# A change to a kernel

A Trainium2 kernel in raw Bass. Each change is traced through the code before it is run; then its result is given, and at the end why.

## The inputs

The reference program's inputs, by name, type and shape:

~~~text
x: float32 [16, 56, 128]
ctx_1024: float32 [16, 1500, 128]
L0_attn_Wqk_t: float32 [128, 128]
L0_attn_Wv_t: float32 [128, 128]
L0_attn_Wo_t: float32 [128, 128]
L0_attn_tau_t: float32 [16, 1, 1]
L0_attn_Wqk_c: float32 [128, 128]
L0_attn_Wv_c: float32 [128, 128]
L0_attn_Wo_c: float32 [128, 128]
L0_attn_tau_c: float32 [8, 1, 1]
L0_attn_ln1_w: float32 [128]
L0_attn_ln1_b: float32 [128]
L0_attn_ln2_w: float32 [128]
L0_attn_ln2_b: float32 [128]
L0_attn_gamma1: float32 [128]
L0_attn_gamma2: float32 [128]
L0_xattn_wq: float32 [128, 128]
L0_xattn_bq: float32 [128]
L0_xattn_wk: float32 [128, 128]
L0_xattn_bk: float32 [128]
L0_xattn_wv: float32 [128, 128]
L0_xattn_bv: float32 [128]
L0_xattn_wo: float32 [128, 128]
L0_xattn_bo: float32 [128]
L0_ffn_gate_w: float32 [8, 128]
L0_ffn_wg: float32 [8, 512, 128]
L0_ffn_wu: float32 [8, 512, 128]
L0_ffn_wd: float32 [8, 128, 512]
~~~

## The kernel

This version passes the check below. Parts that the changes do not touch are left out, as marked.

~~~python
from contextlib import ExitStack
import numpy as np
import concourse.bass as bass
from concourse import mybir
F32 = mybir.dt.float32
F32R = mybir.dt.float32r
ALU = mybir.AluOpType
ACT = mybir.ActivationFunctionType
AX = mybir.AxisListType
B, N, D, S = 16, 56, 128, 1500
H, DH = 16, 8
CH, CD = 8, 16
E, I = 8, 512
EPS = 1e-5
PAIRS = B // 2
PITCH = 64
HQ = H * N
HALF = HQ // 2
KT, KR = 12, S // 12
# ... lines 20 to 23 left out
GH = 4
GROUPS = H // GH
SHIFT_ROW = 3 * GH * DH
BLOCK = 32
BLOCKS = D // BLOCK
OFF_BLOCK = 1e30
TILE = 256
EXTRA = (2 * B * N - 1) // TILE
REGION = -(-B * N // TILE) * TILE
BLANK = E * REGION
# ... lines 34 to 40 stand in the diff
ROWS = ["gamma1", "gamma2", "bv", "bo"]
COLS = ["ln1_w", "ln1_b", "ln2_w", "ln2_b", "bq", "bk", "tau_t", "tau_c"]
class Steps:
    def __init__(self, engine, sem):
        self.engine, self.sem, self.n = engine, sem, 0
    def mark(self, instruction):
        instruction.then_inc(self.sem, 1)
        self.n += 1
    def wait(self):
        self.engine.wait_ge(self.sem, self.n)
    def again(self, engine):
        self.engine = engine
        return self
def shape_constants():
    row = np.arange(128)
    ident = np.eye(128)
    head = (row[:, None] // DH == np.arange(H)[None, :]) * 1.0
    den = (row[:, None] == 32 * (row[None, :] // 32) + 16) * 1.0
    quarter = (row[:, None] // DH % 4 == np.arange(4)[None, :]) * 1.0
    block = np.where(row[:, None] % BLOCK // CD == np.arange(BLOCK)[None, :] // CD, 0.0, OFF_BLOCK)
# ... lines 61 to 67 stand in the diff
    parts = {"ident": ident, "den": den, "block": block,
             "ones": np.ones((128, 128)), "head": head, "quarter": quarter, "before": before, "valid": valid, "lower": lower,
             "ids": ids, "pads": pads, "expert": expert}
    at, lots, n = {}, [], 0
    for name, a in parts.items():
        at[name] = (n, a.shape[1])
        lots.append(a.astype(np.float32))
        n += a.shape[1]
    return np.concatenate(lots, axis=1), at
def build(nc, x_in, ctx_in, mats_in, rows_in, cols_in, gate_in, consts_in, const_at, wgu_in, wd_in, slots_in, out):
    ctx = ExitStack()
    with ctx:
        def sb(name, shape, dt=F32):
            return ctx.enter_context(nc.sbuf_tensor(name, shape, dt))
        def sem(name):
# ... lines 83 to 88 stand in the diff
        cols = sb("cols", [128, len(COLS)])
        gate = sb("gate", [128, E])
        consts = sb("consts", [128, consts_in.shape[1]])
        MAT = {n: mats[:, k, :] for k, n in enumerate(MATS[S1_MATS:])}
        ROW = {n: rows[:, k, :] for k, n in enumerate(ROWS)}
        COL = {n: cols[:, k:k + 1] for k, n in enumerate(COLS)}
        C = {n: consts[:, a:a + w] for n, (a, w) in const_at.items()}
# ... lines 96 to 111 left out
        slots_cleared = sem("slots_cleared")
# ... lines 113 to 127 left out
        def take_moments(step, src):
            step.mark(take_stats(src, range(PAIRS)))
            step.wait()
            join_stats(range(PAIRS))
        def layernorm(dve, step, number, src, dst, ready):
            take_moments(step, src)
            dve.wait_ge(rstd_ready, number + 1)
            normed(dst, src, rstd, ready)
        def power(pool, number, dst, factor, added, pairs=slice(0, PAIRS)):
            nc.gpsimd.tensor_scalar(dst[:, pairs], moments[:, pairs, 1], factor, added, ALU.mult, ALU.add
                                    ).then_inc(eps_added, 1)
            pool.wait_ge(eps_added, number + 2)
            nc.gpsimd.tensor_tensor(dst[:, pairs], dst[:, pairs], minus_half[:, pairs], ALU.pow).then_inc(rstd_ready, 1)
        def layernorm_power(pool, number, pairs=slice(0, PAIRS)):
            pool.wait_ge(moments_ready, number)
# ... lines 143 to 152 left out
        def later(n, first):
            return not isinstance(n, int) or n >= first
# ... lines 155 to 158 left out
        max_turn = sb("max_turn", [128, 2, 128])
# ... lines 160 to 170 left out
        pv_done = sem("pv_done")
        cleared = sem("cleared")
        MISC = PS[:, 7, :]
# ... lines 174 to 177 left out
        def project_keys(pe, b, j, u, c, bank=MISC):
# ... lines 179 to 182 left out
        def project_values(pe, b, j, u, c, bank=MISC):
# ... lines 184 to 190 left out
        def read_keys(act, b, j, u, c, bank=MISC):
# ... lines 192 to 198 left out
            nc.scalar.activation(k_hi[:, j, k], bank[:, 0:KW], ACT.Identity, bias=COL["bk"]).then_inc(k_hi_ready, 1)
            nc.scalar.activation(k_full[:, k], bank[:, 0:KW], ACT.Identity, bias=COL["bk"]).then_inc(k_ready, 1)
# ... lines 201 to 208 left out
        def read_values(dve, b, j, c, bank=MISC):
            dve.wait_ge(v_projected, KC * b + c + 1)
            if c == 0 and later(b, 2):
                dve.wait_ge(pv_done, KT * (b - 1))
            nc.vector.tensor_tensor(
# ... lines 214 to 216 left out
                .broadcast_to([KR, 4, H // 2, 2 * DH]), ALU.add).then_inc(v_ready, 1)
# ... lines 218 to 222 left out
        with s1:
# ... lines 224 to 300 left out
            QUARTER_MASK = C["quarter"].unsqueeze(2).broadcast_to([128, GH, N])
            with nc.Block() as block:
                @block.sync
                def _(sp):
                    sp.dma_start(X[:, :, :], x_in).then_inc(x_loaded, 16)
# ... lines 306 to 310 left out
                    sp.dma_start(gate[:, :], gate_in).then_inc(weights_loaded, 16)
                    load_ctx(sp, 0, 0)
                    load_ctx(sp, 1, 1)
                    sp.dma_start(slots.rearrange("(p a) c -> p (a c)", p=128), slots_in.rearrange("(p a) c -> p (a c)", p=128)
                                 ).then_inc(slots_cleared, 16)
                @block.gpsimd
                def _(pool):
                    nc.gpsimd.memset(minus_half[:, :], -0.5).then_inc(eps_added, 1)
                    nc.gpsimd.memset(max_turn[:, :, :], 0.0)
# ... lines 320 to 325 left out
                    def blocks(p, j):
                        if later(p, 2):
                            pool.wait_ge(logits_done, p - 1)
                        if later(p, 2):
# ... lines 330 to 355 left out
                    nc.gpsimd.memset(gram_left[PITCH // 2:PITCH, :, :], 0.0).then_inc(left_filled, 1)
# ... lines 357 to 451 left out
                def _(dve):
# ... lines 453 to 494 left out
                    def normalise(p, j):
                        dve.wait_ge(exp_ready, p + 1)
                        tile = by_head(probs[:, p % PROBS, :])
                        nc.vector.tensor_reduce(out=row_sum[:, j, :], in_=tile, axis=AX.X, op=ALU.add).then_inc(sum_done, 1)
# ... lines 499 to 515 left out
                    for p in range(PAIRS):
# ... lines 517 to 522 left out
                        if p + 2 == PAIRS:
# ... lines 524 to 527 left out
                            step.wait()
                            join_stats(range(FRONT_PAIRS))
                    def norm_tokens(number, pairs):
                        dve.wait_ge(rstd_ready, number + 1)
# ... lines 532 to 542 left out
                    step.wait()
# ... lines 544 to 556 left out
                    def shift_gram(c):
# ... lines 558 to 562 left out
                        step.wait()
                        step.mark(nc.vector.tensor_reduce(out=least, in_=part, axis=AX.X, op=ALU.min))
                        step.wait()
                        nc.vector.tensor_tensor(part, part, least.unsqueeze(2).broadcast_to(half_of), ALU.subtract
                                                ).then_inc(gram_shift, 1)
                    def weights_of(c):
# ... lines 569 to 571 left out
                        step.wait()
                        step.mark(nc.vector.reciprocal(total, total))
                        step.wait()
# ... lines 575 to 591 left out
                    step.wait()
# ... lines 593 to 600 left out
                def _(pe):
                    def turn_tokens(number, c):
                        pe.wait_ge(y_ready, 2 * number + c + 1)
                        for p in range(4):
                            last = nc.tensor.transpose(PS[:, c, 128 * p:128 * p + 128], Y[:, 4 * c + p, :], C["ident"])
# ... lines 606 to 770 left out
        def load_expert(sp, e, j, gate_up, down):
            sp.dma_start(gate_up, wgu_in[bass.ds(e, 1), :, :].rearrange("a p n -> p (a n)")
                         ).then_inc(gate_up_loaded[j], 16)
            sp.dma_start(down, wd_in[bass.ds(e, 1), :, :, :].rearrange("a p t n -> p (a t) n")
# ... lines 775 to 778 left out
        with s2, s3:
# ... lines 780 to 786 stand in the diff
            HALF_ROWS = HALF_TILES[0].stop
# ... lines 788 to 799 left out
            def bank_turns():
                bank_of, uses = {}, 0
                for t in range(KT):
                    first, second, third = max_chunks(t)
                    before = [("max", n) for n in first]
                    for name, slots in (("key", KEY_SLOTS), ("value", VALUE_SLOTS), ("out", [OUT_SLOT]), ("turn", TURN_SLOTS)):
                        if t in slots:
                            before.append((name, slots.index(t)))
# ... lines 808 to 812 left out
            BANK_OF = bank_turns()
            def bank(name, n):
# ... lines 815 to 822 stand in the diff
            k_stack = sb2("k_stack", [SHIFT_ROW + 1, 2, GROUPS, S], F32R)
# ... lines 824 to 831 left out
            neg_rows = sb2("neg_rows", [HALF_ROWS, 2, 2, 128], F32R)
# ... lines 833 to 835 left out
            TILES, ROWS_RING = E + EXTRA, 4
            HP = PAIRS // 2
            s2.close()
            def sb3(name, shape, dt=F32):
                return s3.enter_context(nc.sbuf_tensor(name, shape, dt))
# ... lines 841 to 859 left out
            begin = sb3("begin", [128, E])
            end = sb3("end", [128, E])
            base = sb3("base", [128, E])
            inside = sb3("inside", [128, EXTRA, E])
            below = sb3("below", [128, EXTRA, E])
            place = sb3("place", [128, EXTRA, E])
            number = sb3("number", [128, 2, EXTRA])
            table = sb3("table", [128, 2, EXTRA], U32)
            more_gate_up = sb3("more_gate_up", [128, 2 * I])
            more_down = sb3("more_down", [128, IT, D])
            tokens = sb3("tokens", [128, ROWS_RING, 2, WIDTH])
            tokensT = sb3("tokensT", [128, 2, TILE])
# ... lines 872 to 877 stand in the diff
            y3_ready = sem("y3_ready")
# ... lines 879 to 887 left out
            rows_doubled = sem("rows_doubled")
# ... lines 889 to 895 stand in the diff
            gate_done = sem("gate_done")
            gated_ready = sem("gated_ready")
            up_done = sem("up_done")
# ... lines 899 to 905 stand in the diff
            ROUTE_BANK, COUNT_BANK = FREE
            ROUTED = [slice(0, PAIRS - 1), slice(PAIRS - 1, PAIRS)]
# ... lines 908 to 925 left out
            max_turned = sem("max_turned")
            rows_ready = sem("rows_ready")
# ... lines 928 to 937 left out
            x2_ready = sem("x2_ready")
# ... lines 939 to 948 left out
            with nc.Block() as block:
                @block.sync
                def _(sp):
                    def load_stack(b, j):
                        if isinstance(b, int) and b < 2:
                            sp.wait_ge(k_lo_ready, KC * (b + 1))
                        else:
                            sp.wait_ge(s_done, KT * (b - 1))
# ... lines 957 to 966 left out
                    def load_shift(b, j, a):
                        sp.wait_ge(rows_ready, 2 * b + a + 1)
                        for r, t in enumerate(range(HALF_TILES[a].start, HALF_TILES[a].stop)):
                            sp.dma_start(q_stack[SHIFT_ROW:SHIFT_ROW + 1, j, 128 * t:128 * t + 128].bitcast(F32),
                                         neg_rows[r:r + 1, j, a, :].bitcast(F32)).then_inc(shift_loaded[j], 16)
# ... lines 972 to 975 left out
                    sp.dma_start(k_stack[SHIFT_ROW:SHIFT_ROW + 1, :, :, :].rearrange("p j g k -> p (j g) k").bitcast(F32),
                                 ones_row.unsqueeze(1).broadcast_to([1, 2 * GROUPS, S])).then_inc(ones_loaded, 16)
# ... lines 978 to 983 left out
                    def period(b, j, u):
# ... lines 985 to 992 left out
                        if isinstance(b, int) and b == B - 3:
                            sp.wait_ge(k_projected, KC * B)
# ... lines 995 to 1010 stand in the diff
                        sp.wait_ge(down_done, 2 * (n - 2))
                        load_expert(sp, e, n % 3, GATE_UP[n % 3], DOWN[n % 3])
                    sp.wait_ge(placed, 16 * 2 * PAIRS)
                    for n in range(ROWS_RING - 1):
                        load_tokens(n, n * REGION)
                    for n in range(3, E):
                        load_weights(n, n)
                        load_tokens(n, n * REGION)
                    sp.wait_ge(table_ready, 1)
                    for x in range(EXTRA):
                        e = sp.value_load(table[0:1, 0, x:x + 1], min_val=0, max_val=E - 1)
# ... lines 1022 to 1027 stand in the diff
                    pool.wait_ge(rstd_ready, 5)
                    nc.gpsimd.memset(ones_row, 1.0).then_inc(ones_ready, 1)
                    pool.wait_ge(ones_ready, 1)
                    nc.gpsimd.memset(heads_out2[:, :, :, N:PITCH], 0.0).then_inc(pads_cleared, 1)
                    pool.wait_ge(pads_cleared, 1)
                    layernorm_power(pool, 5, slice(1, PAIRS))
# ... lines 1034 to 1045 left out
                    def stack_queries(b, j):
                        lay = [SHIFT_ROW, GROUPS, GH, N]
# ... lines 1048 to 1070 left out
                    nc.gpsimd.tensor_tensor(X[:, :, :], X[:, :, :], ROW["bo"].unsqueeze(1).broadcast_to([128, PAIRS, D]),
                                            ALU.add).then_inc(o_scaled, 1)
                    def period(b, j, u):
                        if exists(b + 1, B):
                            if later(b, 1):
                                pool.wait_ge(s_done, KT * b)
# ... lines 1077 to 1083 left out
                        if isinstance(b, int) and b == 0:
# ... lines 1085 to 1093 stand in the diff
                                    slot_rows[:, k, p, :], None).then_inc(placed, 16)
                    layernorm_power(pool, 6, slice(0, PAIRS - 1))
                    pool.wait_ge(y3_ready, 2)
                    pool.wait_ge(s_done, KT * (B - 1))
                    nc.gpsimd.tensor_copy(slot_rows[:, 1, 0:PAIRS - 1, 0:D], slot_rows[:, 0, 0:PAIRS - 1, 0:D]
# ... lines 1099 to 1119 stand in the diff
                        act.wait_ge(y2_turned, c + 1)
                        nc.scalar.copy(dst, src).then_inc(y2_copied, 1)
                    nc.scalar.copy(wk_hi[:, :], MAT["wk"]).then_inc(wk_split, 1)
                    read_keys(act, 1, 1, 0, 0, FIRST_KEY_BANKS[0])
                    copy_y2(0, T[:, 0:2 * PITCH], PS[:, 1, 0:2 * PITCH])
# ... lines 1125 to 1127 left out
                    for p in range(1, PAIRS):
                        last = nc.scalar.activation(Y2[:, p, :], X[:, p, :], ACT.Identity, bias=mean_shift[:, p:p + 1],
# ... lines 1130 to 1132 left out
                    for c, part in enumerate(REST):
                        copy_y2(c + 1, T[:, part], PS[:, 6:8, :].rearrange("p a n -> p (a n)")[:, part])
                    for c, part in enumerate(REST):
# ... lines 1136 to 1140 left out
                    def negate_rows(b, j, u, a):
                        if a == 0 and later(b, 2):
# ... lines 1143 to 1149 stand in the diff
                            act.wait_ge(pv_done, KT * b + t - RING + 1)
                        nc.scalar.activation(P[:, t % RING, :].rearrange("p (a n) -> p a n", a=2),
                                             PS[0:KR, 2 * (t % 2):2 * (t % 2) + 2, 0:HALF], ACT.Exp).then_inc(p_ready, 1)
                    def copy_sums(b):
                        act.wait_ge(pv_done, KT * (b + 1))
# ... lines 1155 to 1162 left out
                    def period(b, j, u):
                        for t in range(KT):
# ... lines 1165 to 1170 left out
                            if exists(b + 1, B) and t in TURN_SLOTS:
                                negate_rows(b + 1, 1 - j, u if j == 0 else u + 1, TURN_SLOTS.index(t))
                            if t == SUMS_SLOT and later(b, 1):
# ... lines 1174 to 1179 left out
                        nc.scalar.activation(gated[:, n % 2, 2 * q:2 * q + 2, :], PS[:, q, :].rearrange("p (t n) -> p t n", t=2),
                                             ACT.Silu).then_inc(gated_ready, 1)
# ... lines 1182 to 1188 stand in the diff
                    copy_sums(B - 1)
# ... lines 1190 to 1192 left out
                    nc.scalar.activation(gated[:, 1, 0, 0:1], C["ones"][:, 0:1], ACT.Silu)
                    for n in range(TILES):
# ... lines 1195 to 1198 left out
                    weigh_results(TILES - 1)
                @block.vector
                def _(dve):
                    step = steps_of["dve"].again(dve)
                    step.mark(take_stats(X, range(1)))
                    step.wait()
# ... lines 1205 to 1210 left out
                    step.wait()
                    join_stats(range(1, PAIRS))
                    first = slice(0, 2 * PITCH)
# ... lines 1214 to 1216 left out
                    step.wait()
                    step.mark(nc.vector.tensor_copy(q_hi[:, first], q_all[:, first]))
                    step.wait()
                    for a in range(2):
                        heads = slice(H // 2 * a, H // 2 * a + H // 2)
                        lay = [128, H // 2, N]
# ... lines 1223 to 1233 left out
                    def join_max(b, a):
                        tiles = HALF_TILES[a]
                        dve.wait_ge(max_taken, QT7 * KC * b + tiles.stop * KC)
                        if later(b, 1):
                            dve.wait_ge(max_turned, 2 * b)
                        nc.vector.tensor_reduce(out=max_turn[:, a, 0:tiles.stop - tiles.start], in_=chunk_max[:, tiles, :],
                                                axis=AX.X, op=ALU.max).then_inc(max_ready, 1)
# ... lines 1241 to 1258 left out
                    def residual(u):
                        dve.wait_ge(out_done, u + 1)
                        nc.vector.tensor_tensor(X[:, bass.ds(u, 1), :], X[:, bass.ds(u, 1), :],
                                                OUT2.unsqueeze(1), ALU.add).then_inc(x2_ready, 1)
                    def norm_stats(pairs):
                        step.mark(take_stats(X, pairs))
                        step.wait()
# ... lines 1266 to 1271 left out
                    def copy_turned(g):
                        pairs = NORM_GROUPS[g][1]
# ... lines 1274 to 1276 left out
                    def route(c):
                        pairs = ROUTED[c]
# ... lines 1279 to 1286 left out
                        step.wait()
# ... lines 1288 to 1293 left out
                        step.wait()
                        before = C["before"].rearrange("p (e f) -> p e f", e=E).unsqueeze(1).broadcast_to(all_pairs)
                        step.mark(nc.vector.tensor_tensor(tie, tie, before, ALU.mult))
                        step.wait()
                        step.mark(nc.vector.tensor_tensor(beat, beat, tie, ALU.add))
                        step.wait()
                        step.mark(nc.vector.tensor_reduce(out=rank[:, pairs, :], in_=beat, axis=AX.X, op=ALU.add))
                        step.wait()
                        last = nc.vector.tensor_scalar(either[:, pairs, :], rank[:, pairs, :], 2.0, C["valid"], ALU.is_lt, ALU.mult)
                        if c == 0:
                            step.mark(nc.vector.tensor_scalar(so_far[:, 0, :], C["expert"], REGION / 128, None, ALU.mult))
                            for p in range(1, PAIRS):
                                step.wait()
                                last = nc.vector.tensor_tensor(so_far[:, p, :], so_far[:, p - 1, :], either[:, p - 1, :], ALU.add)
                                step.mark(last) if p + 1 < PAIRS else last.then_inc(choice_ready, 1)
# ... lines 1309 to 1314 left out
                        step.wait()
# ... lines 1316 to 1319 left out
                        step.wait()
                        step.mark(nc.vector.tensor_reduce(out=share[:, :, pairs], in_=shares[:, :, pairs, :], axis=AX.X, op=ALU.add))
                        step.wait()
                        step.mark(nc.vector.tensor_tensor(share_sum[:, pairs], share[:, 0, pairs], share[:, 1, pairs], ALU.add))
                        step.wait()
                        step.mark(nc.vector.tensor_scalar(share_sum[:, pairs], share_sum[:, pairs], 1e-30, None, ALU.max))
                        step.wait()
                        step.mark(nc.vector.reciprocal(share_sum[:, pairs], share_sum[:, pairs]))
                        step.wait()
# ... lines 1329 to 1334 left out
                        step.wait()
# ... lines 1336 to 1338 left out
                        step.wait()
                        nc.vector.tensor_tensor(slot_index[:, :, pairs], spot[:, :, pairs],
                                                C["pads"].rearrange("p (k a) -> p k a", k=2)[:, :, pairs], ALU.add
                                                ).then_inc(slots_ready, 1)
                    def plan_extras():
                        region = C["expert"]
                        step.mark(nc.vector.scalar_tensor_tensor(count[:, :], region, -float(REGION), count[:, :], ALU.mult, ALU.add))
                        step.wait()
                        step.mark(nc.vector.tensor_scalar(more[:, :], count[:, :], float(TILE), None, ALU.is_gt))
                        for m in range(2, REGION // TILE):
                            step.wait()
                            step.mark(nc.vector.scalar_tensor_tensor(more[:, :], count[:, :], float(m * TILE), more[:, :],
                                                                     ALU.is_gt, ALU.add))
                        step.wait()
                        before = C["before"].rearrange("p (e f) -> p e f", e=E)
                        step.mark(nc.vector.tensor_tensor(more_before[:, :, :], before, more[:, :].unsqueeze(1).broadcast_to([128, E, E]),
                                                          ALU.mult))
                        step.wait()
                        step.mark(nc.vector.tensor_reduce(out=begin[:, :], in_=more_before[:, :, :], axis=AX.X, op=ALU.add))
                        step.wait()
                        nc.vector.tensor_tensor(end[:, :], begin[:, :], more[:, :], ALU.add)
                        step.mark(nc.vector.tensor_scalar(base[:, :], region, float(REGION), float(TILE - BLANK), ALU.mult, ALU.add))
                        step.wait()
                        step.mark(nc.vector.scalar_tensor_tensor(base[:, :], begin[:, :], -float(TILE), base[:, :], ALU.mult, ALU.add))
                        lay = [128, EXTRA, E]
                        turn = C["expert"][:, 0:EXTRA].unsqueeze(2).broadcast_to(lay)
                        nc.vector.tensor_tensor(inside[:, :, :], turn, begin[:, :].unsqueeze(1).broadcast_to(lay), ALU.is_ge)
                        step.mark(nc.vector.tensor_tensor(below[:, :, :], turn, end[:, :].unsqueeze(1).broadcast_to(lay), ALU.is_lt))
                        step.wait()
                        nc.vector.tensor_tensor(inside[:, :, :], inside[:, :, :], below[:, :, :], ALU.mult)
                        step.mark(nc.vector.scalar_tensor_tensor(place[:, :, :], turn, float(TILE),
                                                                 base[:, :].unsqueeze(1).broadcast_to(lay), ALU.mult, ALU.add))
                        step.wait()
                        nc.vector.tensor_tensor(below[:, :, :], inside[:, :, :], region.unsqueeze(1).broadcast_to(lay), ALU.mult)
                        step.mark(nc.vector.tensor_tensor(place[:, :, :], place[:, :, :], inside[:, :, :], ALU.mult))
                        step.wait()
                        nc.vector.tensor_reduce(out=number[:, 0, :], in_=below[:, :, :], axis=AX.X, op=ALU.add)
                        step.mark(nc.vector.tensor_reduce(out=number[:, 1, :], in_=place[:, :, :], axis=AX.X, op=ALU.add))
                        step.wait()
                        nc.vector.tensor_scalar(table[:, 0, :], number[:, 0, :], 0.0, None, ALU.add)
                        nc.vector.tensor_scalar(table[:, 1, :], number[:, 1, :], float(BLANK), None, ALU.add).then_inc(table_ready, 1)
                    def last_period(t):
# ... lines 1381 to 1387 stand in the diff
                    dve.wait_ge(wk_split, 1)
# ... lines 1389 to 1391 left out
                    def period(b, j, u):
                        for t in range(KT):
                            first, second, third = max_chunks(t)
                            mb, mj = max_batch(b, j, t)
                            if exists(mb, B):
                                take_chunks(mb, mj, first)
                            if exists(b + 1, B) and t in VALUE_SLOTS:
# ... lines 1399 to 1410 left out
                            if isinstance(b, int) and b == B - 2 and t == OUT_SLOT:
                                dve.wait_ge(x2_ready, PAIRS - 1)
# ... lines 1413 to 1423 left out
                    dve.wait_ge(x2_ready, PAIRS)
# ... lines 1425 to 1429 left out
                    def copy_tokens(n):
# ... lines 1431 to 1433 left out
                        nc.vector.tensor_copy(tokensT[:, n % 2, :], PS[:, 4 + n % 2, 0:TILE]).then_inc(tokens_copied, 1)
# ... lines 1435 to 1443 left out
                    for n in range(TILES):
                        if n + 1 < TILES:
                            copy_tokens(n + 1)
                        for q in range(2):
# ... lines 1448 to 1453 stand in the diff
                    def first_key(c):
# ... lines 1455 to 1458 left out
                    nc.tensor.transpose(PS[:, 1, 0:2 * PITCH], Y2[:, 0, :], C["ident"]).then_inc(y2_turned, 1)
                    pe.wait_ge(y2_copied, 1)
                    nc.tensor.matmul(PS[:, 0, 0:2 * PITCH], MAT["wq"], T[:, 0:2 * PITCH], start=True, stop=True
# ... lines 1462 to 1478 left out
                    def take_bank(index, released):
                        if index in last_use:
                            pe.wait_ge(*last_use[index])
                        last_use[index] = released
                    def max_scores(b, j, n):
# ... lines 1484 to 1490 left out
                        if later(b, 1):
                            take_bank(max_bank(b, n), (max_taken, QT7 * KC * b + n + 1))
# ... lines 1493 to 1496 left out
                                pe.wait_ge(max_taken, n - 3)
# ... lines 1498 to 1510 stand in the diff
                            pe.wait_ge(q_stacked, b + 1)
                            pe.wait_ge(shift_loaded[j], 16 * QT7 * (u + 1))
                        if later(b, 1) or t >= 2:
                            pe.wait_ge(p_ready, KT * b + t - 1)
                        if t == KT - 1 and exists(b + 2, B):
# ... lines 1516 to 1523 left out
                    def weigh(b, j, t):
                        pe.wait_ge(p_ready, KT * b + t + 1)
# ... lines 1526 to 1536 left out
                        last.then_inc(pv_done, 1)
# ... lines 1538 to 1545 left out
                    def project_out(u):
                        pe.wait_ge(o_scaled, 2 * u + 3)
                        take_bank(BANK_OF["out", 0], (x2_ready, u + 1))
# ... lines 1549 to 1552 left out
                    for n in range(QT7 * KC):
                        max_scores(0, 0, n)
                        if n == TURN_REST:
                            turn_rest()
# ... lines 1557 to 1564 stand in the diff
                    for n in range(AHEAD):
                        max_scores(1, 1, n)
                    pe.wait_ge(ones_loaded, 16)
                    pe.wait_ge(wk_split, 2)
                    def turn_group(g):
                        pe.wait_ge(y3_ready, g + 1)
                        take_bank(NORM_BANKS[g], (y3_copied, g + 1))
                        for i, p in enumerate(NORM_GROUPS[g][1]):
                            last = nc.tensor.transpose(PS[:, NORM_BANKS[g], 128 * i:128 * i + 128], slot_rows[:, 0, p, 0:D], C["ident"])
# ... lines 1574 to 1598 left out
                    def period(b, j, u):
# ... lines 1600 to 1602 left out
                        for t in range(KT):
                            first, second, third = max_chunks(t)
# ... lines 1605 to 1609 left out
                            if exists(b + 2, B) and t in KEY_SLOTS:
# ... lines 1611 to 1614 left out
                                k = slice(KW * c, KW * c + KW)
                                three_passes(bank("key", c)[:, 0:KW], wk_hi[:, :], wk_lo[:, :], ctx_hi[:, k], ctx_lo[:, k]
                                             ).then_inc(k_projected, 1)
                            if exists(b + 1, B) and t in VALUE_SLOTS:
                                c = VALUE_SLOTS.index(t)
                                take_bank(BANK_OF["value", c], (v_ready, KC * (b + 1) + c + 1))
                                project_values(pe, b + 1, 1 - j, u if j == 0 else u + 1, c, bank("value", c))
                            if later(b, 1):
                                if t == DEN_SLOT:
                                    denominators(b - 1)
# ... lines 1625 to 1631 stand in the diff
                            if t in WEIGH_SLOTS:
                                q = WEIGH_SLOTS.index(t) - 1
                                for w in range(QUAD):
                                    if q >= 0:
                                        weigh(b, j, QUAD * q + w)
                                    elif later(b, 1):
                                        weigh(b - 1, 1 - j, KT - QUAD + w)
# ... lines 1639 to 1651 left out
                    def turn_tokens(n):
                        r = n % ROWS_RING
                        pe.wait_ge(tokens_loaded[r], 16 * (n // ROWS_RING + 1))
# ... lines 1655 to 1657 left out
                            last = nc.tensor.transpose(PS[:, 4 + n % 2, 128 * a:128 * a + 128], tokens[:, r, a, 0:D], C["ident"])
# ... lines 1659 to 1689 left out
def lay_out(a):
# ... lines 1691 to 1696 left out
    wo = np.zeros((2, 2, 4, 32, D), f)
# ... lines 1698 to 1700 left out
    wo = wo.reshape(4, 128, D)
    mats = [a["L0_attn_" + n] for n in MATS[:6]] + [a["L0_xattn_" + n].T for n in MATS[6:9]] + list(wo)
    mats = np.ascontiguousarray(np.stack(mats, axis=1))
    rows = np.stack([a["L0_attn_gamma1"], a["L0_attn_gamma2"], a["L0_xattn_bv"], a["L0_xattn_bo"]])
    rows = np.ascontiguousarray(np.broadcast_to(rows, (128, 4, D)))
    cols = np.stack([a["L0_attn_ln1_w"], a["L0_attn_ln1_b"], a["L0_attn_ln2_w"], a["L0_attn_ln2_b"],
                     a["L0_xattn_bq"], a["L0_xattn_bk"],
# ... lines 1708 to 1725 stand in the diff
    from concourse.bass_utils import run_bass_kernel_spmd
# ... lines 1727 to 1729 left out
    got = run_bass_kernel_spmd(nc, [arrays], core_ids=[0]).results[0]["out"]
    halves = [got[PITCH * e:PITCH * e + N] for e in range(2)]
    return np.ascontiguousarray(np.stack(halves, axis=0).transpose(2, 0, 1, 3)).reshape(B, N, D)
~~~

## The check

Each version is built for the chip and then run in the instruction-level simulator with its race detector on. The run must end, and the outputs must be finite and agree with the reference within bounds. A version can fail by a data race, a semaphore race, a deadlock, NaN or inf, wrong values, a read of memory that it has not written, or a refusal by the build. The simulator fills memory that was never written with NaN and refuses most reads of bytes that still belong to an earlier tile. The race detector takes semaphore waits and drains, with what follows from them, as order. Queue order serves between TensorE's matmuls and transposes, except in the row-tile case below; on another engine it does not order a compute instruction's write after an earlier compute instruction's read, whatever the distance. It also counts as data races, when nothing orders them, two engines on one PSUM bank and 32-partition quadrant, reads included; two matmuls from different row tiles of one tiling mode into one bank and quadrant; and two Pool instructions in which different Q7 cores both read or both write the same 16 partitions, the cores being counted from each operand's start partition. A wait on an engine's compute instruction covers its earlier compute instructions. Most reads of SBUF or PSUM bytes last written under another tensor's name are refused, padding included.

## Change 1, to the kernel above

~~~diff
--- before.py
+++ after.py
@@ -34,7 +34,6 @@
 DUMP = BLANK + TILE
 SLOTS = DUMP + 2 * PAIRS * 2 * (PITCH - N)
 WIDTH = D + 2
-UNUSED = TILE // PAIRS - 2 * (PITCH - N)
 U32 = mybir.dt.uint32
 MATS = ["Wqk_t", "Wv_t", "Wo_t", "Wqk_c", "Wv_c", "Wo_c", "wq", "wk", "wv", "wo0", "wo1", "wo2", "wo3"]
 S1_MATS = 6
@@ -61,7 +60,7 @@
     before = np.broadcast_to((np.arange(E)[None, :] < np.arange(E)[:, None]) * 1.0, (128, E, E)).reshape(128, -1)
     valid = (row[:, None] % PITCH < N) * 1.0
     lower = (row[:, None] < row[None, :]) * 1.0
-    ids = row[:, None] * PAIRS + np.arange(PAIRS)[None, :]
+    ids = np.concatenate([128 * PAIRS * k + row[:, None] * PAIRS + np.arange(PAIRS)[None, :] for k in range(2)], axis=1)
     spare = np.where(row % PITCH < N, 0, DUMP + 2 * PAIRS * (row // PITCH * (PITCH - N) + row % PITCH - N))
     pads = np.where(valid > 0, 0, spare[:, None] + np.arange(2 * PAIRS)[None, :])
     expert = np.broadcast_to(np.arange(E)[None, :], (128, E))
@@ -83,6 +82,7 @@
             return ctx.enter_context(nc.semaphore(name))
         PS = ctx.enter_context(nc.psum_tensor("PS", [128, 8, 512], F32))
         slots = nc.dram_tensor("slots", (SLOTS, WIDTH), F32, kind="Internal").ap()
+        parts = nc.dram_tensor("parts", (2 * 128 * PAIRS + TILE, D), F32, kind="Internal").ap()
         X = sb("X", [128, PAIRS, D])
         mats = sb("mats", [128, len(MATS) - S1_MATS, D])
         rows = sb("rows", [128, len(ROWS), D])
@@ -780,7 +780,7 @@
             EARLY = 8
             MAX_PLACES = [(2, 0, 2), (0, 0, 0), (1, 2, 0), (1, 0, 0), (0, 1, 0), (1, 0, 1),
                           (1, 0, 0), (1, 0, 0), (1, 0, 0), (2, 1, 1), (0, 0, 1), (0, 1, 1)]
-            KEY_SLOTS, VALUE_SLOTS, TURN_SLOTS = [5, 6, 7], [1, 2, 4], [3, 8]
+            KEY_SLOTS, VALUE_SLOTS, TURN_SLOTS = [3, 5, 7], [1, 2, 4], [3, 8]
             SUMS_SLOT, DEN_SLOT, INVERT_SLOTS, SCALE_SLOT, OUT_SLOT = 1, 2, [3, 4], 4, 8
             RING, QUAD, WEIGH_SLOTS = 6, 4, [0, 5, 9]
             HALF_TILES = [slice(0, -(-HALF // 128)), slice(-(-HALF // 128), QT7)]
@@ -815,8 +815,10 @@
                 return PS[:, BANK_OF[name, n], :]
             def max_bank(b, n):
                 return BANK_OF["max", n] if later(b, 1) else 2 + n % 4
-            def turn_bank(b, a):
-                return bank("turn", a) if later(b, 1) else MISC
+            def turn_place(j, a):
+                return BANK_OF["out", 0] if a == 1 and j == 0 else BANK_OF["turn", a]
+            def turn_bank(b, j, a):
+                return PS[:, turn_place(j, a), :] if later(b, 1) else MISC
             q_all = sb2("q_all", [128, B * PITCH])
             Y2 = q_all[:, :].rearrange("p (a d) -> p a d", a=PAIRS)
             q_hi = sb2("q_hi", [128, B * PITCH], F32R)
@@ -872,6 +874,7 @@
             gated = sb3("gated", [128, 2, IT, TILE])
             hidden = sb3("hidden", [128, 2, IT, TILE])
             results = sb3("results", [128, 2, 2, D])
+            both_parts = sb3("both_parts", [128, 2, PAIRS, D])
             T3 = ctxT[:, 0, 0:PAIRS * 128]
             GATE_UP = [w_gate_up[:, 0, :], w_gate_up[:, 1, :], more_gate_up[:, :]]
             DOWN = [w_down[:, 0, :, :], w_down[:, 1, :, :], more_down[:, :, :]]
@@ -889,7 +892,9 @@
             slots_ready = sem("slots_ready")
             placed = sem("placed")
             table_ready = sem("table_ready")
-            x2_stored = sem("x2_stored")
+            stored = sem("stored")
+            summed = sem("summed")
+            parts_loaded = [sem("parts_loaded_0"), sem("parts_loaded_1")]
             tokens_loaded = [sem(f"tokens_loaded_{i}") for i in range(ROWS_RING)]
             tokens_turned = sem("tokens_turned")
             tokens_copied = sem("tokens_copied")
@@ -899,7 +904,7 @@
             hidden_ready = sem("hidden_ready")
             down_done = sem("down_done")
             results_ready = sem("results_ready")
-            added = sem("added")
+            moved = [sem(f"moved_{i}") for i in range(ROWS_RING)]
             NORM_GROUPS = [(0, range(0, HP)), (1, range(HP, PAIRS - 1)), (1, range(PAIRS - 1, PAIRS))]
             FREE = [index for index in TURNING_BANKS if index != BANK_OF["out", 0]]
             NORM_BANKS = [FREE[0], FREE[1], FREE[1]]
@@ -995,16 +1000,12 @@
                             for e in range(2):
                                 load_expert(sp, e, e, GATE_UP[e], DOWN[e])
                     pipelined(sp, period, B)
-                    sp.wait_ge(x2_ready, PAIRS - 1)
-                    sp.dma_start(out[0:128, 0:PAIRS - 1, :], X[:, 0:PAIRS - 1, :]).then_inc(x2_stored, 16)
                     sp.wait_ge(x2_ready, PAIRS)
-                    sp.dma_start(out[0:128, PAIRS - 1:, :], X[:, PAIRS - 1:, :]).then_inc(x2_stored, 16)
-                    sp.dma_start(out[128:, :, :], X[0:UNUSED, :, :]).then_inc(x2_stored, 16)
                     load_expert(sp, 2, 2, GATE_UP[2], DOWN[2])
                     def load_tokens(n, first):
                         r = n % ROWS_RING
                         if n >= ROWS_RING:
-                            sp.wait_ge(added, 32 * (n - ROWS_RING + 1))
+                            sp.wait_ge(moved[r], 32 * (n // ROWS_RING))
                         sp.dma_start(tokens[:, r, :, :], slots[bass.ds(first, TILE), :].rearrange("(a p) c -> p a c", p=128)
                                      ).then_inc(tokens_loaded[r], 16)
                     def load_weights(n, e):
@@ -1022,6 +1023,17 @@
                         first = sp.value_load(table[0:1, 1, x:x + 1], min_val=0, max_val=BLANK)
                         load_weights(E + x, e)
                         load_tokens(E + x, first)
+                    for r in range(ROWS_RING):
+                        sp.wait_ge(moved[r], 32 * len(range(r, TILES, ROWS_RING)))
+                    halves = [slice(0, HP), slice(HP, PAIRS)]
+                    by_rank = parts[0:2 * 128 * PAIRS, :].rearrange("(k p a) d -> p k a d", k=2, a=PAIRS)
+                    for h, pairs in enumerate(halves):
+                        for k in range(2):
+                            sp.dma_start(both_parts[:, k, pairs, :], by_rank[:, k, pairs, :]).then_inc(parts_loaded[h], 16)
+                    for h, pairs in enumerate(halves):
+                        sp.wait_ge(summed, h + 1)
+                        sp.dma_start(out[:, pairs, :], X[:, pairs, :]).then_inc(stored, 16)
+                    sp.wait_ge(stored, 16 * len(halves))
                 @block.gpsimd
                 def _(pool):
                     layernorm_power(pool, 4, slice(0, 1))
@@ -1085,9 +1097,8 @@
                             pool.wait_ge(copies_loaded, 16 * STACK_DMAS)
                     split_context(2, 0, 1)
                     pipelined(pool, period, B)
-                    def place_rows(c):
-                        pool.wait_ge(slots_ready, c + 1)
-                        for p in range(ROUTED[c].start, ROUTED[c].stop):
+                    def place_rows(c, pairs):
+                        for p in pairs:
                             for k in range(2):
                                 nc.gpsimd.indirect_dma_start(
                                     slots, bass.IndirectOffsetOnAxis(ap=slot_index[:, k, p:p + 1], axis=0),
@@ -1099,21 +1110,20 @@
                                           ).then_inc(rows_doubled, 1)
                     pool.wait_ge(rows_doubled, 1)
                     pool.wait_ge(slots_cleared, 16)
-                    place_rows(0)
+                    pool.wait_ge(pv_done, KT * B)
+                    pool.wait_ge(slots_ready, 1)
+                    place_rows(0, range(0, 3))
                     layernorm_power(pool, 7, slice(PAIRS - 1, PAIRS))
+                    place_rows(0, range(3, PAIRS - 1))
                     pool.wait_ge(rows_doubled, 2)
-                    place_rows(1)
-                    pool.wait_ge(x2_stored, 48)
-                    every_row = out.rearrange("p a d -> (p a) d")
+                    pool.wait_ge(slots_ready, 2)
+                    place_rows(1, range(PAIRS - 1, PAIRS))
                     for n in range(TILES):
                         pool.wait_ge(results_ready, 2 * (n + 1))
-                        if n >= 1:
-                            pool.wait_ge(added, 32 * n)
                         for a in range(2):
                             row = tokens[:, n % ROWS_RING, a, D + 1:D + 2].bitcast(U32)
-                            nc.gpsimd.indirect_dma_start(every_row, bass.IndirectOffsetOnAxis(ap=row, axis=0),
-                                                         results[:, n % 2, a, :], None, compute_op=ALU.add).then_inc(added, 16)
-                    pool.wait_ge(added, 32 * TILES)
+                            nc.gpsimd.indirect_dma_start(parts, bass.IndirectOffsetOnAxis(ap=row, axis=0),
+                                                         results[:, n % 2, a, :], None).then_inc(moved[n % ROWS_RING], 16)
                 @block.scalar
                 def _(act):
                     def copy_y2(c, dst, src):
@@ -1143,7 +1153,7 @@
                             act.wait_ge(shift_loaded[j], 16 * QT7 * u)
                         act.wait_ge(max_turned, 2 * b + a + 1)
                         r = slice(0, HALF_TILES[a].stop - HALF_TILES[a].start)
-                        nc.scalar.mul(neg_rows[r, j, a, :], turn_bank(b, a)[r, 0:128], -1.0).then_inc(rows_ready, 1)
+                        nc.scalar.mul(neg_rows[r, j, a, :], turn_bank(b, j, a)[r, 0:128], -1.0).then_inc(rows_ready, 1)
                     def exps(b, t):
                         act.wait_ge(s_done, KT * b + t + 1)
                         if later(b, 1) or t >= RING:
@@ -1182,7 +1192,7 @@
                     def weigh_results(n):
                         act.wait_ge(down_done, 2 * n + 2)
                         if n >= 2:
-                            act.wait_ge(added, 32 * (n - 1))
+                            act.wait_ge(moved[(n - 2) % ROWS_RING], 32 * ((n - 2) // ROWS_RING + 1))
                         for a in range(2):
                             nc.scalar.activation(results[:, n % 2, a, :], PS[:, 6 + n % 2, D * a:D * a + D], ACT.Copy,
                                                  scale=tokens[:, n % ROWS_RING, a, D:D + 1]).then_inc(results_ready, 1)
@@ -1381,7 +1391,7 @@
                         if t == 1:
                             copy_turned(0)
                             copy_turned(1)
-                            ids = C["ids"].unsqueeze(1).broadcast_to([128, 2, PAIRS])
+                            ids = C["ids"].rearrange("p (k a) -> p k a", k=2)
                             nc.vector.tensor_copy(slot_rows[:, :, :, D + 1].bitcast(U32), ids)
                         if t == SCALE_SLOT:
                             route(0)
@@ -1448,6 +1458,15 @@
                             multiply(n, q)
                         if n == 1:
                             plan_extras()
+                    for h in range(2):
+                        dve.wait_ge(parts_loaded[h], 32)
+                        pairs = slice(HP * h, HP * h + HP)
+                        for k in range(2):
+                            last = nc.vector.tensor_tensor(X[:, pairs, :], X[:, pairs, :], both_parts[:, k, pairs, :], ALU.add)
+                            if k == 0:
+                                step.mark(last)
+                                step.wait()
+                        last.then_inc(summed, 1)
                 @block.tensor
                 def _(pe):
                     pe.wait_ge(v_ready, KC)
@@ -1498,13 +1517,13 @@
                         t, c = n // KC, n % KC
                         nc.tensor.matmul(PS[:, max_bank(b, n), 0:KW], q_block_hi[:, j, 128 * t:128 * t + 128],
                                          k_hi[:, j, KW * c:KW * c + KW], start=True, stop=True).then_inc(max_scored, 1)
-                    def turn_max(b, a):
+                    def turn_max(b, j, a):
                         pe.wait_ge(max_ready, 2 * b + a + 1)
                         if later(b, 1):
-                            take_bank(BANK_OF["turn", a], (rows_ready, 2 * b + a + 1))
+                            take_bank(turn_place(j, a), (rows_ready, 2 * b + a + 1))
                         elif a == 1:
                             pe.wait_ge(rows_ready, 1)
-                        nc.tensor.transpose(turn_bank(b, a)[:, 0:128], max_turn[:, a, :], C["ident"]).then_inc(max_turned, 1)
+                        nc.tensor.transpose(turn_bank(b, j, a)[:, 0:128], max_turn[:, a, :], C["ident"]).then_inc(max_turned, 1)
                     def scores(b, j, u, t):
                         if t == 0:
                             pe.wait_ge(stack_loaded[j], 16 * STACK_DMAS * (u + 1))
@@ -1557,8 +1576,8 @@
                         if n == PROJECT_REST:
                             project_rest()
                         if n == HALF_TILES[0].stop * KC + 5:
-                            turn_max(0, 0)
-                    turn_max(0, 1)
+                            turn_max(0, 0, 0)
+                    turn_max(0, 0, 1)
                     for index in TURNING_BANKS:
                         last_use[index] = (max_taken, QT7 * KC)
                     pe.wait_ge(rows_ready, 2)
@@ -1625,7 +1644,7 @@
                                 if t == OUT_SLOT and j == 0:
                                     project_out(u - 1)
                             if exists(b + 1, B) and t in TURN_SLOTS:
-                                turn_max(b + 1, TURN_SLOTS.index(t))
+                                turn_max(b + 1, 1 - j, TURN_SLOTS.index(t))
                             if exists(mb, B):
                                 for n in second:
                                     max_scores(mb, mj, n)
@@ -1708,18 +1727,14 @@
                      np.repeat(a["L0_attn_tau_t"].reshape(H), DH), np.repeat(a["L0_attn_tau_c"].reshape(CH), CD)], axis=1)
     wgu = np.concatenate([a["L0_ffn_wg"].transpose(0, 2, 1), a["L0_ffn_wu"].transpose(0, 2, 1)], axis=2)
     wd = a["L0_ffn_wd"].reshape(E, D, IT, 128).transpose(0, 3, 2, 1)
-    row = np.arange(128)
-    pad_rows = row[row % PITCH >= N]
-    pad_ids = (pad_rows[:, None] * PAIRS + np.arange(PAIRS)[None, :]).reshape(-1).astype(np.uint32)
     slots = np.zeros((SLOTS, WIDTH), f)
-    unused = np.concatenate([pad_ids, 128 * PAIRS + np.arange(TILE - len(pad_ids), dtype=np.uint32)])
-    slots[:, D + 1] = unused[np.arange(SLOTS) % TILE].view(f)
+    slots[:, D + 1] = (2 * 128 * PAIRS + np.arange(SLOTS) % TILE).astype(np.uint32).view(f)
     return {"slots_in": slots, "x_in": x, "ctx_in": np.ascontiguousarray(a["ctx_1024"].transpose(0, 2, 1)), "mats_in": mats, "rows_in": rows,
             "cols_in": np.ascontiguousarray(cols), "gate_in": np.ascontiguousarray(a["L0_ffn_gate_w"].T),
             "consts_in": shape_constants()[0], "wgu_in": np.ascontiguousarray(wgu), "wd_in": np.ascontiguousarray(wd)}
 def program(nc, arrays):
     args = {k: nc.dram_tensor(k, v.shape, mybir.dt.from_np(v.dtype), kind="ExternalInput").ap() for k, v in arrays.items()}
-    out = nc.dram_tensor("out", (128 + UNUSED, PAIRS, D), F32, kind="ExternalOutput").ap()
+    out = nc.dram_tensor("out", (128, PAIRS, D), F32, kind="ExternalOutput").ap()
     build(nc, const_at=shape_constants()[1], out=out, **args)
 def kernel(**inputs):
     import concourse.bacc as bacc
~~~

### Trace

1. Hunks in order.
- `UNUSED` is removed.
- `ids` grows from 8 to 16 columns: `1024*k + 8*row + a`.
- New Internal DRAM tensor `parts`, (2304, 128).
- `KEY_SLOTS` goes from [5,6,7] to [3,5,7].
- `turn_place(j, a)` sends turn a=1, j=0 to the "out" bank.
- New SBUF `both_parts` [128,2,8,128], 8 KiB per partition.
- Semaphores `stored`, `summed`, `parts_loaded[2]` and `moved[4]` replace `x2_stored` and `added`.
- SP no longer stores X early. `load_tokens` waits on `moved[r]`. SP gains a tail that loads `parts` and stores `out`.
- Pool: `place_rows` is split and waits on `pv_done`. The result DMAs are now plain scatters into `parts`.
- Act: `negate_rows` takes the new bank, and `weigh_results` waits on `moved`.
- DVE: the `ids` view changes, and a final sum into X is added.
- PE: `turn_max` gets j.
- Host: slot ids become `2048 + i % 256`, and `out` shrinks to 128 rows.

2. Ids. `C["ids"].rearrange("p (k a) -> p k a", k=2)` gives [128,2,8], matching `slot_rows[:, :, :, D + 1]`. The concatenation has width 16 and `const_at` takes its width from the array. Values run to 1024+127*8+7 = 2047, exact in fp32. The Pool copy of rank 0 to rank 1 covers `0:D` only, so column D+1 keeps both ranks' ids.

3. Turn banks. Does `turn_max` in the out bank meet `project_out`? In a period with j=0, t=8, PE issues `project_out(u - 1)` in the out bank, then `turn_max(b+1, 1, 1)`, which goes to `BANK_OF["turn", 1]`. With j=1 the argument is 0 and the turn uses the out bank; that period issues no `project_out`. `take_bank` waits for the earlier release and records `(rows_ready, 2*b+a+1)`. Act reads through the same `turn_bank(b, j, a)`, and its call passes `1 - j`. For b=0 both sides use MISC. Closed by `take_bank(turn_place(j, a), ...)`.

4. `KEY_SLOTS`. Banks are assigned by `bank_turns` from the list, and PE tests `t in KEY_SLOTS`. At t=3 the key projection is issued before `turn_max`. The Act lines that consume the slot are left out, so their order cannot be traced; nothing printed contradicts it.

5. `moved` counts. Tile n gives `moved[n%4]` two increments of 16. `load_tokens(4)` waits `moved[0] >= 32`, tile 0 done. `load_tokens(8)` waits 64. `weigh_results(2)` waits `moved[0] >= 32`, so `results[:, 0]` is free. `weigh_results(6)` waits `moved[0] >= 64`, tiles 0 and 4. Last: EXTRA = 1791//256 = 6, TILES = 14, n=13 waits `moved[3] >= 96`, tiles 3, 7, 11. Can tile 4's increments fill tile 0's count? Its tokens load only after `moved[0] >= 32`, so each wait has one set of increments. No cycle: Pool needs `results_ready`, which needs the scatters of earlier tiles only.

6. Removed serialisation. The old `pool.wait_ge(added, 32 * n)` ordered the scatters of successive tiles. Now tiles n and n+1 can be in flight together. For real tokens the ids are unique by rank and token. Padding slots carry `2048 + i % 256`, so an empty slot at the same place in regions 0 and 1 names the same row of `parts`. Six extra tiles may also all start at BLANK. The Trainium skill's page on DMA states that two DMAs through one engine are not ordered in their writes. Tiles two apart are ordered by Act's `moved` wait, but adjacent ones are not. This is an unordered write pair on DRAM into rows nobody reads. Whether the detector resolves indirect rows does not show: `place_rows` scatters without waits passed, but those rows are distinct. It remains a possible race.

7. SP tail. It waits `moved[r]` at 32*len(range(r,14,4)): 128, 128, 96, 96. That matches all the scatters. `by_rank = parts[0:2048]` as (k p a) gives row 1024k+8p+a, matching the ids. Four loads follow, two per `parts_loaded[h]`, and DVE waits 32. DVE adds k=0, marks, waits, adds k=1, then increments `summed`. SP stores after `summed >= h+1`. The order is sound.

8. Who writes every row of `parts[0:2048]`? The load takes all 128 partitions. Partitions with `row % 64 >= 56` are padding: 56..63 and 120..127. For these, `either` is multiplied by `valid`, and `C["pads"]` gives `DUMP + ...` with DUMP = 8192+256 = 8448. Their slot rows go to 8448 and above.

9. Are those DUMP slots ever loaded as tokens? Regular tiles load `n * REGION`, 1024n, 256 rows each, at most up to 7424. Extras load `first`, capped by `max_val=BLANK` = 8192, so rows end at 8447. DUMP is never loaded. Ids 8p+a for p in 56..63, for example 448..511, thus never reach a scatter through token rows.

10. Could blank slots supply them? The old host code put `pad_ids` into `unused`, so padding slots aimed at the pad rows, and `out` had first been stored from X. The new host line gives every slot `2048 + i % 256`. No memset or DMA initialises `parts`; its only writers are the scatters. So rows 448..511, 960..1023 and the same plus 1024 are never written: 256 rows.

11. Consequence. `sp.dma_start(both_parts[:, k, pairs, :], by_rank[:, k, pairs, :])` reads these rows on every schedule. Unwritten memory holds NaN, so what these loads read for `both_parts` on partitions 56..63 and 120..127 is NaN. `kernel` slices off the pad rows, but the reads of NaN occur on the way.

12. `both_parts` space: its total cannot be formed from the printed lines. Its bytes are written by the DMA in full under its own name before the DVE reads them.

13. Ranking. The unwritten read of `parts` is certain on every schedule. The write overlap of padding rows comes earlier in time but depends on whether the detector follows indirect rows. The forecast is a read of never-written DRAM, with NaN in its pad rows.

Verdict before the run: it reads memory that it has not written, or goes out of bounds (chance of passing: 16 in 100).

### Result

The version failed with a data race.

~~~text
RaceCondition: Single-core race (core 0)
WRITE(parts) without proper synchronization with prior op WRITE(parts) that updates moved_3 to 32, but this WRITE only waited on moved_3 >= 0. Both are SDMA packets (numbered per (queue, engine) ring, over the whole run, in the order their producers registered them): prior is packet #23 on SWDGE queue 0 (qPoolDynamic) engine 7; current is packet #25 on SWDGE queue 0 (qPoolDynamic) engine 7: same ring (engine 7), but no packet from #23 up to (not including) #25 carries DMB or WB, and a bit on the later packet itself orders nothing before it. Remedy: DMB or WB on the earlier packet (or one betwe [cut]
Prior Instruction I-2003 :  PL DMACopy out=[dt.float32@parts_set:[[128, 2304], [1, 128]]] in=[dt.float32@results_set+384:[[512, 128], [1, 128]], dt.uint32@tokens_set+1039:[[1040, 128], [1, 1]], R[Pool_last_index_2001]] queue=qPoolDynamic mode=Copy oob_is_err=True cce_op=AluOpType.bypass single_packet=False ant_dge_precooked=False  update:S[moved_3]+=16
Current Instruction I-2010 :  PL DMACopy out=[dt.float32@parts_set:[[128, 2304], [1, 128]]] in=[dt.float32@results_set+128:[[512, 128], [1, 128]], dt.uint32@tokens_set+259:[[1040, 128], [1, 1]], R[Pool_last_index_2008]] queue=qPoolDynamic mode=Copy oob_is_err=True cce_op=AluOpType.bypass single_packet=False ant_dge_precooked=False  update:S[moved_0]+=16
~~~

## Why change 1 failed

Another version passed the same check. Against the failing version:

~~~diff
--- before.py
+++ after.py
@@ -31,7 +31,7 @@
 EXTRA = (2 * B * N - 1) // TILE
 REGION = -(-B * N // TILE) * TILE
 BLANK = E * REGION
-DUMP = BLANK + TILE
+DUMP = BLANK + EXTRA * TILE
 SLOTS = DUMP + 2 * PAIRS * 2 * (PITCH - N)
 WIDTH = D + 2
 U32 = mybir.dt.uint32
@@ -82,7 +82,7 @@
             return ctx.enter_context(nc.semaphore(name))
         PS = ctx.enter_context(nc.psum_tensor("PS", [128, 8, 512], F32))
         slots = nc.dram_tensor("slots", (SLOTS, WIDTH), F32, kind="Internal").ap()
-        parts = nc.dram_tensor("parts", (2 * 128 * PAIRS + TILE, D), F32, kind="Internal").ap()
+        parts = nc.dram_tensor("parts", (2 * 128 * PAIRS + SLOTS, D), F32, kind="Internal").ap()
         X = sb("X", [128, PAIRS, D])
         mats = sb("mats", [128, len(MATS) - S1_MATS, D])
         rows = sb("rows", [128, len(ROWS), D])
@@ -312,6 +312,10 @@
                     load_ctx(sp, 0, 0)
                     load_ctx(sp, 1, 1)
                     sp.dma_start(slots.rearrange("(p a) c -> p (a c)", p=128), slots_in.rearrange("(p a) c -> p (a c)", p=128)
+                                 ).then_inc(slots_cleared, 16)
+                    pad = (PITCH - N) * PAIRS * D
+                    sp.dma_start(parts[0:2 * 128 * PAIRS, :].rearrange("(k p) d -> k (p d)", k=4)[:, N * PAIRS * D:],
+                                 slots_in.rearrange("a c -> (a c)")[0:4 * pad].rearrange("(k n) -> k n", k=4)
                                  ).then_inc(slots_cleared, 16)
                 @block.gpsimd
                 def _(pool):
@@ -1020,7 +1024,7 @@
                     sp.wait_ge(table_ready, 1)
                     for x in range(EXTRA):
                         e = sp.value_load(table[0:1, 0, x:x + 1], min_val=0, max_val=E - 1)
-                        first = sp.value_load(table[0:1, 1, x:x + 1], min_val=0, max_val=BLANK)
+                        first = sp.value_load(table[0:1, 1, x:x + 1], min_val=0, max_val=BLANK + x * TILE)
                         load_weights(E + x, e)
                         load_tokens(E + x, first)
                     for r in range(ROWS_RING):
@@ -1109,7 +1113,7 @@
                     nc.gpsimd.tensor_copy(slot_rows[:, 1, 0:PAIRS - 1, 0:D], slot_rows[:, 0, 0:PAIRS - 1, 0:D]
                                           ).then_inc(rows_doubled, 1)
                     pool.wait_ge(rows_doubled, 1)
-                    pool.wait_ge(slots_cleared, 16)
+                    pool.wait_ge(slots_cleared, 32)
                     pool.wait_ge(pv_done, KT * B)
                     pool.wait_ge(slots_ready, 1)
                     place_rows(0, range(0, 3))
@@ -1375,17 +1379,18 @@
                         nc.vector.tensor_tensor(inside[:, :, :], turn, begin[:, :].unsqueeze(1).broadcast_to(lay), ALU.is_ge)
                         step.mark(nc.vector.tensor_tensor(below[:, :, :], turn, end[:, :].unsqueeze(1).broadcast_to(lay), ALU.is_lt))
                         step.wait()
-                        nc.vector.tensor_tensor(inside[:, :, :], inside[:, :, :], below[:, :, :], ALU.mult)
-                        step.mark(nc.vector.scalar_tensor_tensor(place[:, :, :], turn, float(TILE),
-                                                                 base[:, :].unsqueeze(1).broadcast_to(lay), ALU.mult, ALU.add))
+                        step.mark(nc.vector.tensor_tensor(inside[:, :, :], inside[:, :, :], below[:, :, :], ALU.mult))
                         step.wait()
                         nc.vector.tensor_tensor(below[:, :, :], inside[:, :, :], region.unsqueeze(1).broadcast_to(lay), ALU.mult)
-                        step.mark(nc.vector.tensor_tensor(place[:, :, :], place[:, :, :], inside[:, :, :], ALU.mult))
+                        step.mark(nc.vector.tensor_tensor(place[:, :, :], inside[:, :, :], base[:, :].unsqueeze(1).broadcast_to(lay), ALU.mult))
                         step.wait()
                         nc.vector.tensor_reduce(out=number[:, 0, :], in_=below[:, :, :], axis=AX.X, op=ALU.add)
                         step.mark(nc.vector.tensor_reduce(out=number[:, 1, :], in_=place[:, :, :], axis=AX.X, op=ALU.add))
                         step.wait()
                         nc.vector.tensor_scalar(table[:, 0, :], number[:, 0, :], 0.0, None, ALU.add)
+                        step.mark(nc.vector.scalar_tensor_tensor(number[:, 1, :], C["expert"][:, 0:EXTRA], float(TILE), number[:, 1, :],
+                                                                 ALU.mult, ALU.add))
+                        step.wait()
                         nc.vector.tensor_scalar(table[:, 1, :], number[:, 1, :], float(BLANK), None, ALU.add).then_inc(table_ready, 1)
                     def last_period(t):
                         if t == 1:
@@ -1728,7 +1733,7 @@
     wgu = np.concatenate([a["L0_ffn_wg"].transpose(0, 2, 1), a["L0_ffn_wu"].transpose(0, 2, 1)], axis=2)
     wd = a["L0_ffn_wd"].reshape(E, D, IT, 128).transpose(0, 3, 2, 1)
     slots = np.zeros((SLOTS, WIDTH), f)
-    slots[:, D + 1] = (2 * 128 * PAIRS + np.arange(SLOTS) % TILE).astype(np.uint32).view(f)
+    slots[:, D + 1] = (2 * 128 * PAIRS + np.arange(SLOTS)).astype(np.uint32).view(f)
     return {"slots_in": slots, "x_in": x, "ctx_in": np.ascontiguousarray(a["ctx_1024"].transpose(0, 2, 1)), "mats_in": mats, "rows_in": rows,
             "cols_in": np.ascontiguousarray(cols), "gate_in": np.ascontiguousarray(a["L0_ffn_gate_w"].T),
             "consts_in": shape_constants()[0], "wgu_in": np.ascontiguousarray(wgu), "wd_in": np.ascontiguousarray(wd)}
~~~

The message names two scatters into `parts`. The first reads `results` at +384 and `tokens` at +1039 (3\*260+130+129), so ring slot 3, a=1. The second reads +128 and +259, so ring slot 0, a=1. With `moved_3` at 32, these are tiles 3 and 4.

The change dropped `pool.wait_ge(added, 32 * n)`. `weigh_results` orders only tiles two apart, through `moved[(n - 2) % ROWS_RING]`. Blank slots carry `2048 + np.arange(SLOTS) % TILE`. REGION is a multiple of TILE, so blank slot i of every tile names row 2048+i. Two adjacent tiles, both blank at one i ≥ 128, write one row with no order between them.

The rule comes from the message (same ring, no DMB or WB between) and agrees with the skill's DMA page: writes through one engine are unordered.

The repair gives each slot its own id, `2048 + np.arange(SLOTS)`, and grows `parts` to match. Unused extra tiles get separate blank areas: `DUMP = BLANK + EXTRA * TILE`, the `x * TILE` term in `number`, and the higher `max_val`. Scatters still overlap in time in the passing version; distinct rows protect them. That removes the overlap rather than hiding it.

A chip would not be harmed by this race: rows from 2048 up are never loaded, since `by_rank` covers `parts[0:2 * 128 * PAIRS, :]`.

The trace in hindsight. Step 6 found the overlap, then left it as "a possible race" because "Whether the detector resolves indirect rows does not show". Its own next clause answers this. The passing `place_rows` issues scatters into `slots` back to back without waits, so a checker that ignored row indices would have objected there, and one that resolves them must catch repeated ids.

Counting also shows how common blanks are: 14 tiles hold 3584 slots and only 1792 are filled, so half are blank.

Step 13 then ranked the unwritten read first, although `sp.wait_ge(moved[r], ...)` puts every scatter before that read. Steps 8 to 11 are right about the code: 256 pad rows of `parts` have no writer in the failing version. That fault was not reached by this run. The passing version does not have it: SP fills those rows from `slots_in`, and Pool waits for `slots_cleared` at 32 before its placing scatters.

To carry over. When a change drops the wait between successive indirect scatters, list the destination rows of the filler entries too, across every pair of tiles that can now be in flight together. Rows that nobody reads still count as a write race for the checker.
